# A change to a kernel

A Trainium2 kernel in raw Bass for eight cores. Each change is traced through the code before it is run; then its result is given, and at the end why.

## The inputs

From the reference program:

~~~python
kernel_name = 'mk_seq_postln_d1_jaxref_2048_d8f579'
~~~

The reference program's inputs, by name, type and shape, before any split over the cores:

~~~text
L0_attn_x: float32 [2, 4096, 2048]
L0_attn_wq_down: float32 [1536, 2048]
L0_attn_wq_up: float32 [2048, 1536]
L0_attn_wq_rope: float32 [1024, 1536]
L0_attn_q_norm_w: float32 [1536]
L0_attn_wkv_down: float32 [512, 2048]
L0_attn_kv_norm_w: float32 [512]
L0_attn_wkv_up: float32 [4096, 512]
L0_attn_wk_rope: float32 [64, 2048]
L0_attn_wo: float32 [2048, 2048]
L0_ffn_router_weight: float32 [8, 2048]
L0_ffn_sh_gate: float32 [8192, 2048]
L0_ffn_sh_up: float32 [8192, 2048]
L0_ffn_sh_down: float32 [2048, 8192]
L0_ffn_r_gate: float32 [1024, 2048]
L0_ffn_r_up: float32 [1024, 2048]
L0_ffn_r_down: float32 [2048, 1024]
~~~

## The kernel

This version passes the check below. Parts that the changes do not touch are left out, as marked.

~~~python
import numpy as np
import ml_dtypes
from contextlib import ExitStack
import concourse.bass as bass
import concourse.mybir as mybir
from concourse.bass_utils import run_bass_kernel_spmd
F32 = mybir.dt.float32
BF16 = mybir.dt.bfloat16
AX = mybir.AxisListType.X
AF = mybir.ActivationFunctionType
ALU = mybir.AluOpType
NH, DN, DR, DV = 16, 128, 64, 128
QR, KVR, D = 1536, 512, 2048
S = 4096
TOK = 1024
EPS_RMS, EPS_LN = 1e-6, 1e-5
SCALE = float(1.0 / np.sqrt(DN + DR))
PI = float(np.pi)
LN1E4 = float(np.log(10000.0))
NDC = D // 128
NRC = QR // 128
NKC = KVR // 128
NGI = 72
NGR = NGI // 8
class Sem:
    __slots__ = ("h", "n")
    def __init__(self, nc, st, name):
        self.h = st.enter_context(nc.semaphore(name))
        self.n = 0
    def inc(self, inst, k=1):
        inst.then_inc(self.h, k)
        self.n += k
    def wait(self, eng):
        if self.n:
            eng.wait_ge(self.h, self.n)
class Tokens:
    def __init__(self, nc, st):
        self.nc, self.st = nc, st
        self.held = {}
    def counter(self, name):
        return Sem(self.nc, self.st, name)
    def done(self, sem_, inst, k=1):
        sem_.inc(inst, k)
        return (sem_, sem_.n)
    def need(self, eng, *tokens):
        for tok in tokens:
            if tok is None:
                continue
            key = (id(eng), id(tok[0]))
            if self.held.get(key, 0) < tok[1]:
                self.held[key] = tok[1]
                eng.wait_ge(tok[0].h, tok[1])
def emit_pro(nc, tk, at, PS, kvc, kr, xb, wkd, wqd, wqu, wqr, knw, qnw, pos,
             qspn, qspp):
    ten, vec, sca, gps, syn = nc.tensor, nc.vector, nc.scalar, nc.gpsimd, nc.sync
    need, done = tk.need, tk.done
    NB, NT = S // 512, S // 128
    X = [at(f"X{i}", [128, NDC * 512], BF16, 40 + 16 * i) for i in range(3)]
    WKD = at("WKD", [128, NDC * 576], BF16, 88)
    WQD = at("WQD", [128, 3 * NDC * 512], BF16, 106)
    qcT = at("qcT", [128, NRC * TOK], BF16, 154)
    wbk = at("wbk", [128, KVR], F32, 178)
    wbq = at("wbq", [128, QR], F32, 180)
    cst = [at(f"cst{i}", [128, KVR], BF16, o) for i, o in
           enumerate((186, 187, 203, 204, 205))]
    kt1 = at("kt1", [128, 256], F32, 188)
    kt2 = at("kt2", [128, 256], F32, 189)
    kst = [at(f"kst{i}", [128, 512], BF16, 190 + i) for i in range(2)]
    CT = at("CT", [128, NT * 32], F32, 192)
    ST = at("ST", [128, NT * 32], F32, 196)
    qst = at("qst", [128, QR], BF16, 200)
    smalls = at("smalls", [128, 224], F32, 206)
    kpos, fi, ifa, ifb, ssk, rk = (smalls[:, 32 * k:32 * k + 32]
                                   for k in range(6))
    ssq, rq = smalls[:, 192:200], smalls[:, 200:208]
    ang, tbo, tbf = (at(f"tb{i}", [128, 1024], F32, 154 + 4 * i)
                     for i in range(3))
    tbk = at("tbk", [128, 1024], mybir.dt.int32, 166)
    c_pe, c_act, c_dve, c_pool = (tk.counter(f"p_{e}")
                                  for e in ("pe", "act", "dve", "pool"))
    d_in = [tk.counter(f"d_in{i}") for i in range(3)]
    d_wk = [tk.counter(f"d_wkd{i}") for i in range(4)]
    d_x0 = [tk.counter(f"d_x0{i}") for i in range(4)]
    d_x = [tk.counter(f"d_x{i}") for i in range(3)]
    d_wq = [tk.counter(f"d_wq{i}") for i in range(3)]
    d_ct = [tk.counter(f"d_ct{i}") for i in range(len(cst))]
    d_kt = [tk.counter(f"d_kt{i}") for i in range(2)]
    d_qt = tk.counter("d_qt")
    d_wr = [tk.counter(f"d_wr{i}") for i in range(2)]
    d_wu = [tk.counter(f"d_wu{i}") for i in range(4)]
    d_rt = [tk.counter(f"d_rt{i}") for i in range(8)]
    d_rs = tk.counter("d_rs")
    d_qs = [tk.counter(f"d_qs{i}") for i in range(4)]
    def pe(inst):
        return done(c_pe, inst)
    def act(inst):
        return done(c_act, inst)
    def dve(inst):
        return done(c_dve, inst)
    def pool(inst):
        return done(c_pool, inst)
    def bank(b, a=0, w=512):
        return PS[:, b * 512 + a:b * 512 + a + w]
    pos_in = done(d_in[0], syn.dma_start(kpos, pos), 16)
    wk_in, x0_in, x_in, wq_in = [], [], {}, []
    def load_x(kb, *after):
        need(gps, *after)
        x_in[kb] = done(d_x[kb % 3], gps.dma_start(
            X[kb % 3][:].rearrange("p (c t) -> p c t", c=NDC),
            xb[kb].rearrange("c p t -> p c t")), 16)
    def load_wq(s, *after):
        need(gps, *after)
        wq_in.append(done(d_wq[s], gps.dma_start(
            WQD[:, s * 8192:(s + 1) * 8192].rearrange("p (c r) -> p c r",
                                                      c=NDC),
            wqd[s].rearrange("c p r -> p c r")), 16))
    for c in range(4):
        if c > 1:
            need(gps, x0_in[c - 2])
        wk_in.append(done(d_wk[c], gps.dma_start(
            WKD[:, c * 2304:(c + 1) * 2304].rearrange("p (c r) -> p c r", c=4),
            wkd[4 * c:4 * c + 4].rearrange("c p r -> p c r")), 16))
        x0_in.append(done(d_x0[c], gps.dma_start(
            X[0][:, c * 2048:(c + 1) * 2048].rearrange("p (c t) -> p c t",
                                                       c=4),
            xb[0, 4 * c:4 * c + 4].rearrange("c p t -> p c t")), 16))
    need(syn, x0_in[0])
    wbk_in = done(d_in[1], syn.dma_start(
        wbk[:], knw.partition_broadcast(128)), 16)
    t = pool(gps.iota(fi, [[1, 32]], channel_multiplier=0,
                      allow_small_or_imprecise_dtypes=True))
    need(gps, t)
    for i in range(2):
        zero_in = pool(gps.memset(kst[i][:], 0.0))
    load_x(1, x0_in[2])
    load_x(2, x0_in[3])
    load_wq(0, x_in[1])
    load_wq(1, x_in[2])
    load_wq(2, wq_in[0])
    need(syn, x_in[1])
    wbq_in = done(d_in[2], syn.dma_start(
        wbq[:], qnw.partition_broadcast(128)), 16)
    c_hi = float(np.float32(LN1E4 / 32.0))
    c_lo = LN1E4 / 32.0 - c_hi
    need(vec, t)
    dve(vec.tensor_scalar(ifa, fi, -c_hi, 0.0, ALU.mult, ALU.add))
    t = dve(vec.tensor_scalar(ifb, fi, -c_lo, 0.0, ALU.mult, ALU.add))
    need(vec, t)
    t = dve(vec.tensor_tensor(ifa, ifa, ifb, ALU.add))
    need(sca, t)
    t = act(sca.activation(ifb, ifa, AF.Exp))
    need(vec, t, pos_in)
# ... lines 153 to 184 left out
    free = {}
    x_used = {}
    rotated = [None]
    ct_done, kt_done, qt_done = [None] * len(cst), [None] * 2, None
    def kv_mm(kb, i, dc, b, kb_, ko):
        xs = X[kb % 3][:, dc * 512 + i * 128:dc * 512 + i * 128 + 128]
        ten.matmul(bank(b), xs, WKD[:, dc * 576:dc * 576 + 512],
                   start=(dc == 0), stop=(dc == NDC - 1))
        return ten.matmul(bank(kb_, ko, 64), xs,
                          WKD[:, dc * 576 + 512:dc * 576 + 576],
                          start=(dc == 0), stop=(dc == NDC - 1))
    def scale_of(r, ss, n, after):
        need(vec, after)
        t = dve(vec.tensor_scalar(r, ss, 1.0 / n, EPS_RMS, ALU.mult, ALU.add))
        need(sca, t)
        t = act(sca.activation(r, r, AF.Sqrt))
        need(vec, t)
        return dve(vec.reciprocal(r, r))
    def kv_norm(n, b, t):
# ... lines 204 to 212 left out
        ct_done[s] = done(d_ct[s], syn.dma_start(
            kvc[:].rearrange("p (c t) -> p c t", c=NKC)
            [:, :, n * 128:(n + 1) * 128], cst[s][:], transpose=True), 16)
    def rotate(src, n, cs, sn, t1, t2, dst, after):
        s4 = src.rearrange("p n (h f) -> p n h f", h=2)
        need(vec, after, rotated[0], *tab_in)
        dve(vec.tensor_tensor(
            t1.rearrange("p (n h f) -> p n h f", h=2, f=32), s4, cs, ALU.mult))
# ... lines 221 to 230 left out
        return t, rotated[0]
    def k_rope(kb, src, after, banks):
        s = kb % 2
        need(vec, kt_done[s], zero_in)
        c4 = CT[:, kb * 128:kb * 128 + 128].rearrange("p (n f) -> p n f", f=32)
        s4 = ST[:, kb * 128:kb * 128 + 128].rearrange("p (n f) -> p n f", f=32)
        t, t2 = rotate(
            src, 4, c4.unsqueeze(2).to_broadcast([128, 4, 2, 32]), s4,
            kt1[:], kt2[:],
            kst[s][:].rearrange("p (n f) -> p n f", f=128), after)
        for b in banks:
            free[b] = t
        need(syn, t2)
        kt_done[s] = done(d_kt[s], syn.dma_start(
            kr[:, kb * 512:kb * 512 + 512].rearrange("k (b q) -> k b q", b=4),
            kst[s][:].rearrange("q (b k) -> q b k", b=4), transpose=True), 16)
    def q_slab(kb, s, b):
        need(ten, wq_in[s], free.get(b))
        for dc in range(NDC):
            mm = ten.matmul(
                bank(b), X[kb % 3][:, dc * 512:dc * 512 + 128],
                WQD[:, s * 8192 + dc * 512:s * 8192 + dc * 512 + 512],
                start=(dc == 0), stop=(dc == NDC - 1))
        x_used[kb] = pe(mm)
    def q_norm(kb, b):
        nonlocal qt_done
        src = bank(b, 0, QR)
        need(sca, x_used[kb], qt_done)
        t = act(sca.activation(qst[:], src, AF.Square,
                               accum_out=ssq[:, kb:kb + 1]))
        t = scale_of(rq[:, kb:kb + 1], ssq[:, kb:kb + 1], QR, t)
        need(vec, t, wbq_in)
        t = dve(vec.scalar_tensor_tensor(
            qst[:], src, rq[:, kb:kb + 1], wbq[:], ALU.mult, ALU.mult))
        free[b] = free[b + 1] = free[b + 2] = t
        need(syn, t)
        qt_done = done(d_qt, syn.dma_start(
            qcT[:].rearrange("p (c t) -> p c t", c=NRC)
            [:, :, kb * 128:(kb + 1) * 128], qst[:], transpose=True), 16)
    def q_down(kb):
        for s in range(3):
            q_slab(kb, s, s)
        q_norm(kb, 0)
    for c in range(4):
        need(ten, wk_in[c], x0_in[c])
        for i in range(4):
            for dc in range(4 * c, 4 * c + 4):
                mm = kv_mm(0, i, dc, i, 4 + i, 0)
            if c == 3:
                kv_norm(i, i, pe(mm))
    t = (c_pe, c_pe.n)
    k_rope(0, PS[:, 2048:4096].rearrange("p (n f) -> p n f", f=512)
           [:, :, 0:64], t, (4, 5, 6, 7))
    def kv_tile(kb, i):
        n = kb * 4 + i
        b, kb_ = 3 + n % 2, 5 + kb % 2
        need(ten, x_in[kb], free.get(b), free.get(kb_) if i == 0 else None)
        for dc in range(NDC):
            mm = kv_mm(kb, i, dc, b, kb_, i * 64)
        t = x_used[kb] = pe(mm)
        kv_norm(n, b, t)
        if i == 3:
            k_rope(kb, bank(kb_, 0, 256).rearrange("p (n f) -> p n f", f=64),
                   t, (kb_,))
    for kb in range(1, 3):
        for i in range(4):
            kv_tile(kb, i)
    for s in range(3):
        q_slab(0, s, s)
        q_slab(1, s, 3 + s)
    load_x(3, x_used[0])
    load_x(4, x_used[1])
    q_norm(0, 0)
    q_norm(1, 3)
    q_down(2)
    load_x(5, x_used[2])
    for kb in range(3, NB):
        kv_tile(kb, 0)
        q_down(kb)
        for i in range(1, 4):
            kv_tile(kb, i)
        if kb + 3 < NB:
            load_x(kb + 3, x_used[kb])
    kv_in = [*ct_done, *kt_done]
    WR = [at(f"WR{i}", [128, NRC * 512], BF16, o) for i, o in
          enumerate((72, 40))]
    WU = [at(f"WU{i}", [128, NRC * 512], BF16, o) for i, o in
          enumerate((56, 88, 124, 136))]
    qt1 = at("qt1", [128, 1024], F32, 148)
    qt2 = at("qt2", [128, 1024], F32, 52)
    rst = [at(f"rst{i}", [128, 1024], BF16, 100 + 2 * i) for i in range(8)]
    rT = [at(f"rT{i}", [128, 1024], BF16, o) for i, o in
          enumerate((*range(178, 192, 2), 84))]
    qns = [at(f"qns{i}", [128, 512], BF16, 68 + i) for i in range(4)]
    wr_in, wu_in = [], []
    for i in range(2):
        need(gps, x_used[NB - 3 + i])
        wr_in.append(done(d_wr[i], gps.dma_start(
            WR[i][:].rearrange("p (c r) -> p c r", c=NRC),
            wqr[i].rearrange("c p r -> p c r")), 16))
    for g in range(4):
        need(gps, x_used[NB - 1])
        wu_in.append(done(d_wu[g], gps.dma_start(
            WU[g][:].rearrange("p (c r) -> p c r", c=NRC),
            wqu[g].rearrange("c p r -> p c r")), 16))
    rt_done, qs_done = [], [None] * 4
    need(syn, *kv_in)
    for i in range(8):
        b = i % 2 * 2
        need(ten, free.get(b), free.get(b + 1), qt_done, *wr_in)
        for s in range(2):
            for rc in range(NRC):
                mm = ten.matmul(
                    bank(b + s), qcT[:, rc * TOK + i * 128:
                                     rc * TOK + i * 128 + 128],
                    WR[s][:, rc * 512:rc * 512 + 512],
                    start=(rc == 0), stop=(rc == NRC - 1))
        t = pe(mm)
        c1 = CT[:, i * 128:i * 128 + 32].unsqueeze(1)
        s1 = ST[:, i * 128:i * 128 + 32].unsqueeze(1)
# ... lines 351 to 357 left out
        rt_done.append(done(d_rt[i], syn.dma_start(
            rT[i][:].rearrange("k (b q) -> k b q", b=8),
            rst[i][:].rearrange("q (b k) -> q b k", b=8), transpose=True), 16))
    rope_done = t2
    n = 0
    for h in range(NH):
        for tt in range(2):
            b, u = 4 + n % 4, n % 4
            n += 1
            need(ten, wu_in[h // 4], free.get(b))
            for rc in range(NRC):
                mm = ten.matmul(
                    bank(b), WU[h // 4][:, rc * 512 + h % 4 * 128:
                                        rc * 512 + h % 4 * 128 + 128],
                    qcT[:, rc * TOK + tt * 512:rc * TOK + tt * 512 + 512],
                    start=(rc == 0), stop=(rc == NRC - 1))
            need(sca, pe(mm), qs_done[u])
            free[b] = act(sca.activation(qns[u][:], bank(b), AF.Copy))
            need(syn, free[b])
            qs_done[u] = done(d_qs[u], syn.dma_start(
                qspn[h, :, tt * 512:tt * 512 + 512], qns[u][:]), 16)
            if 4 <= n < 12:
                i = n - 4
# ... lines 381 to 385 left out
    return {"kv": kv_in, "q": [*qs_done, rs_done, rope_done], "bank": free,
            "x": x_used[NB - 1], "qt": qt_done, "rope": rope_done, "rt": rt_done}
def emit_attn(nc, tk, at, PS, kvc, kr, qspn, qspp, wku, msk, OH,
              rdy):
    ten, vec, sca, gps, syn = nc.tensor, nc.vector, nc.scalar, nc.gpsimd, nc.sync
    need, done = tk.need, tk.done
    VH = [at(f"VH{i}", [128, S], BF16, 72 + 8 * i) for i in range(3)]
    NKB = 12
    KB = at("KB", [128, NKB * 512], BF16, 104)
# ... lines 395 to 398 left out
    P = [at(f"P{i}", [128, 1024], BF16, o) for i, o in
         enumerate((*range(96, 104, 2), *range(172, 192, 2)))]
    NP = len(P)
    qn = [at(f"qnC{i}", [128, TOK], BF16, 192 + 2 * i) for i in range(2)]
# ... lines 403 to 412 left out
    idi = at("idi", [128, 128], F32, 207)
    c_pe, c_act, c_dve, c_pool = (tk.counter(f"a_{e}")
                                  for e in ("pe", "act", "dve", "pool"))
    d_msk = tk.counter("d_msk")
    d_q = [tk.counter(f"d_q{i}") for i in range(2)]
    d_wk = [tk.counter(f"d_wk{i}") for i in range(2)]
    d_tp = [tk.counter(f"d_tp{t}") for t in range(9)]
    def pe(inst):
        return done(c_pe, inst)
    def act(inst):
        return done(c_act, inst)
    def dve(inst):
        return done(c_dve, inst)
    def pool(inst):
        return done(c_pool, inst)
    blocks = []
# ... lines 429 to 431 left out
    NB = len(blocks)
# ... lines 433 to 435 left out
    wk_in, wk_used = {}, {}
    q_in, s_end = {}, {}
    k_in, v_in = {}, {}
    bank = rdy["bank"]
    s_free = [max(bank[2 * i], bank[2 * i + 1], key=lambda t: t[1])
              for i in range(3)]
    f_free = [bank[6], bank[7]]
# ... lines 443 to 446 left out
    pt_in = {}
    pv_used = {}
    o_in = {}
    n_blk = [0]
    def load_wk(g):
        need(gps, wk_used.get(g - 2))
        wk_in[g] = done(d_wk[g % 2], gps.dma_start(
            wkg[g % 2][:].rearrange("p (c o) -> p c o", c=NKC),
            wku_r[:, :, g * 512:(g + 1) * 512]), 16)
    def load_q(h):
        u = h % 2
        need(syn, s_end.get(h - 2))
        done(d_q[u], syn.dma_start(qn[u][:], qspn[h]), 16)
        q_in[h] = done(d_q[u], syn.dma_start(qp[u][0:64, :], qspp[h // 2, h % 2 * 64:h % 2 * 64 + 64]), 16)
    def fbank(f):
        return PS[:, 3072 + f * 512:3584 + f * 512]
    def fill_bank():
        f_last[0] = 1 if pv_left[0] else 1 - f_last[0]
        return f_last[0]
    def kslot(h, blk):
        n = (h * 8 + 7 - blk) % NKB
        return KB[:, n * 512:(n + 1) * 512]
    def evict(on_act, dst, src, tok):
        if on_act:
            need(sca, tok)
            return act(sca.activation(dst, src, AF.Copy))
        need(vec, tok)
        return dve(vec.tensor_copy(dst, src))
    def k_job(h, j, on_act=True):
        f = fill_bank()
        g, hh, blk = h // 2, h % 2, 7 - j
# ... lines 478 to 484 left out
        wk_used[g] = pe(mm)
        f_free[f] = evict(on_act, kslot(h, blk), fbank(f), wk_used[g])
        k_in.setdefault(h, {})[on_act] = f_free[f]
    def vslot(g, kc):
        return VH[(2 * g + kc // 16) % 3][:, kc % 16 * 256:kc % 16 * 256 + 256]
    def v_job(g, i, on_act=True):
        f = fill_bank()
        need(ten, f_free[f], wk_in[g])
# ... lines 493 to 499 left out
        wk_used[g] = pe(mm)
        o = i % 8 * 512
        f_free[f] = evict(on_act, VH[(2 * g + i // 8) % 3][:, o:o + 512],
                          fbank(f), wk_used[g])
        v_in.setdefault(g, {})[on_act] = f_free[f]
    def pv_chunk(h, t0, c):
        Pt = PtA if t0 == 1 else PtB
        lo = max(t0, c + 1) - t0
        if c == 0:
            pv_left[0] = 1
            need(ten, f_free[0], *v_in[h // 2].values(),
                 *(pt_in[(h, t)] for t in range(t0, t0 + 4)))
        for kc in range(4 * c, 4 * c + 4):
            mm = ten.matmul(
                fbank(0)[:, lo * 128:512],
                vslot(h // 2, kc)[:, (h % 2) * 128:(h % 2) * 128 + 128],
                Pt[:, kc * 512 + lo * 128:kc * 512 + 512],
                start=(kc == 0), stop=(kc == 4 * t0 + 11))
        pv_used[(h, t0, c)] = pe(mm)
        if c == t0 + 2:
            pv_left[0] = int(t0 == 5)
            o = h * TOK + (t0 - 1) * 128
            f_free[0] = o_in[(h, t0)] = evict(
                False, OH[:, o:o + 512], fbank(0), pv_used[(h, t0, c)])
    def col(a, h, b, e=1):
        o = (h % 2) * NB + b
        return a[:, o:o + e]
# ... lines 527 to 529 left out
    def s_block(h, b):
# ... lines 531 to 535 left out
        B = PS[:, w3 * 1024:w3 * 1024 + w]
# ... lines 537 to 563 left out
    def exp_block(h, b, w3, pr, B, s_in, nm_in):
# ... lines 565 to 567 left out
        need(sca, s_in, nm_in, p_free[pr])
        s_free[w3] = sum_in[(h, b)] = act(sca.activation(
            P[pr][:, 0:w], B, AF.Exp, bias=col(nm, h, b), scale=SCALE,
            accum_out=col(ssum, h, b)))
        bs = cols_of[t]
        if b == bs[-1] and len(bs) > 1:
            fs_in[(h, t)] = act(sca.activation(
                col(fs, h, bs[0], len(bs)), col(nm, h, bs[0], len(bs)),
                AF.Exp, bias=col(nm, h, b), scale=-1.0))
    def finish(h, t):
        bs = cols_of[t]
        o = (h % 2) * 8 + t - 1
        r = rt[:, o:o + 1]
        if len(bs) > 1:
            need(vec, sum_in[(h, bs[-1])], fs_in[(h, t)])
            tt = dve(vec.scalar_tensor_tensor(
                jnk[:, 0:len(bs)], col(fs, h, bs[0], len(bs)), 1.0,
                col(ssum, h, bs[0], len(bs)), ALU.mult, ALU.mult,
                accum_out=tot[:, o:o + 1]))
            need(vec, tt)
            r_in = dve(vec.reciprocal(r, tot[:, o:o + 1]))
        else:
            need(vec, sum_in[(h, bs[0])])
            r_in = dve(vec.reciprocal(r, col(ssum, h, bs[0])))
        for b in bs:
            w = blocks[b][2]
            pr = ring_of[(h, b)]
            need(gps, r_in)
            p_in = pool(gps.tensor_scalar(
                P[pr][:, 0:w], P[pr][:, 0:w], r,
                col(fs, h, b) if len(bs) > 1 else 1.0, ALU.mult, ALU.mult))
            to_turn.append((h, b, pr, p_in))
    def turn_blocks():
        while to_turn:
            h, b, pr, p_in = to_turn[0]
            t, off, w = blocks[b]
            t0 = 1 if t < 5 else 5
            freed = (h - 1, t0, (off + w) // 512 - 1)
            if h > 0 and freed not in pv_used:
                return
            to_turn.pop(0)
            Pt = (PtA if t < 5 else PtB)[:].rearrange("k (c q) -> k c q",
                                                      q=512)
            need(syn, p_in, pv_used.get(freed))
            pt_in[(h, t)] = done(d_tp[t], syn.dma_start(
                Pt[:, off // 128:(off + w) // 128,
                   (t - t0) * 128:(t - t0) * 128 + 128],
                P[pr][:, 0:w].rearrange("q (c k) -> q c k", k=128),
                transpose=True), 16)
            if b == cols_of[t][-1]:
                for i in cols_of[t]:
                    p_free[ring_of[(h, i)]] = pt_in[(h, t)]
                    n_free[ring_of[(h, i)]] = 0
    load_wk(0)
    load_wk(1)
    need(gps, rdy["qt"])
    msk_in = done(d_msk, gps.dma_start(mskb[:], msk), 16)
    t = pool(gps.iota(idi[:], [[1, 128]], channel_multiplier=-1,
                      allow_small_or_imprecise_dtypes=True))
    need(vec, t, rdy["qt"])
    idb_in = dve(vec.tensor_scalar(idb[:], idi[:], 0.0, 1.0, ALU.is_equal,
                                   ALU.mult))
    need(gps, t, rdy["rope"])
    for i in range(2):
        zero_in = pool(gps.memset(qp[i][64:128, :], 0.0))
    need(syn, *rdy["q"])
    load_q(0)
# ... lines 635 to 639 left out
    for h in range(NH):
        jobs = []
        last = h == NH - 1
        if h > 0:
            b0, step, a0 = (2, 1.2, 18) if last else (3.5, 1.55, 16.5)
            jobs += [(b0 + step * c, pv_chunk, (h - 1, 5, c))
                     for c in range(8)]
            jobs += [(a0 + 1.2 * c, pv_chunk, (h - 1, 1, c))
                     for c in range(4)]
        if not last:
            for j, p in enumerate((0, 2, 8, 11, 15.5, 20, 24.5, 28.5)):
                jobs.append((p, k_job, (h + 1, j)))
        if h == 0:
            jobs += [(1 + 2.1 * i, v_job, (0, i))
                     for i in range(16)]
        elif not last:
            g = (h + 1) // 2
            for i in range(8):
# ... lines 658 to 661 left out
        for b in range(NB):
            now = []
            while jobs and jobs[0][0] <= unit:
                now.append(jobs.pop(0))
            now.sort(key=lambda x: x[1] is pv_chunk)
            if now and now[0][1] is not pv_chunk:
                _, fn, a = now.pop(0)
                fn(*a)
            if held:
                exp_block(*held.pop())
            for _, fn, a in now:
                fn(*a)
            held.append(s_block(h, b))
            t, off, w = blocks[b]
            unit += w // 512
            if late and late[0][0] <= h * NB + b:
                finish(*late.pop(0)[1:])
            turn_blocks()
            if b == cols_of[t][-1]:
                late.append((h * NB + b + 2, h, t))
            if b == 3 and h >= 1 and h + 1 < NH:
                load_q(h + 1)
            if b == 8 and h % 2 == 1 and h // 2 + 2 < NH // 2:
                load_wk(h // 2 + 2)
        for _, fn, a in jobs:
            fn(*a)
        if last:
            exp_block(*held.pop())
            for _, *a in late:
                finish(*a)
            turn_blocks()
        if h == NH - 2:
            yield {"kv_used": wk_used[NH // 2 - 1], "s14": s_end[h]}
    for c in range(8):
        pv_chunk(NH - 1, 5, c)
    res = {"pvb": {c: pv_used[(NH - 1, 5, c)] for c in range(8)},
           "ob": o_in[(NH - 1, 5)], "s15": s_end[NH - 1],
           "s_free": s_free, "f_free": f_free}
    yield res
    for c in range(4):
        pv_chunk(NH - 1, 1, c)
    res["pva"] = pv_used[(NH - 1, 1, 3)]
    res["oa"] = o_in[(NH - 1, 1)]
    yield res
def emit_tail(nc, tk, at, PS, xr, wo_, rw, wgu, wdn, out_, OH, attn):
    ten, vec, sca, gps, syn = nc.tensor, nc.vector, nc.scalar, nc.gpsimd, nc.sync
    need, done = tk.need, tk.done
    NT = TOK // 128
    xs = [at(f"xs{i}", [128, D], F32, o) for i, o in
          enumerate((104, 144, 152, 160, 112, 120, 128, 136))]
    x1T = at("x1T", [128, NDC * TOK], BF16, 168)
    W0 = at("W0", [128, 16384], BF16, 0)
    W1 = at("W1", [128, 16384], BF16, 72)
    stg = [at(f"stg{i}", [128, D], BF16, 32 + 4 * i) for i in range(2)]
    rwt = [stg[i][:].bitcast(F32) for i in range(2)]
    gs = [at(f"gs{i}", [128, 512], BF16, 200 + i) for i in range(2)]
    small = at("small", [128, 448], F32, 202.75)
    names = (("stats", 24), ("mv", 2), ("sdv", 1), ("rst", 1), ("nmr", 1),
             ("lg", 8), ("lgh", 8), ("tmk", 8), ("m1", 1), ("m2", 1),
             ("cmb", 1))
    part, o = {}, 0
    for name, k in names:
        part[name] = small[:, o:o + k * NT]
        o += k * NT
    stats, mv, sdv, rst, nmr, lg, lgh, tmk, m1, m2, cmb = (
        part[name] for name, _ in names)
    pg = [PS[:, 2048 + k * 512:2560 + k * 512] for k in range(2)]
    pu = [PS[:, 3072 + k * 512:3584 + k * 512] for k in range(2)]
    pd = [PS[:, k * 512:(k + 1) * 512] for k in range(4)]
    c_pe, c_act, c_dve = (tk.counter(f"c_{e}") for e in ("pe", "act", "dve"))
    d_xs = [tk.counter(f"d_xs{i}") for i in range(2 * NT)]
    d_wo = [tk.counter(f"d_wo{i}") for i in range(4)]
    d_tr = [tk.counter(f"d_tr{i}") for i in range(2)]
    d_gu = [tk.counter(f"d_gu{i}") for i in range(4)]
    d_wd = [tk.counter(f"d_wd{i}") for i in range(4)]
    d_rw = [tk.counter(f"d_rw{i}") for i in range(2)]
    d_out = tk.counter("d_out")
    def pe(inst):
        return done(c_pe, inst)
    def act(inst):
        return done(c_act, inst)
    def dve(inst):
        return done(c_dve, inst)
    def xtile(i, a=0, b=D):
        return xs[i][:, a:b]
    pd_free = [None] * 4
    n_pd = [0]
    def next_pd():
        k = n_pd[0] % 4
        n_pd[0] += 1
        need(ten, pd_free[k])
        return k
    def row_stats(i, db, after):
        need(vec, after)
        return dve(vec.bn_stats(
            stats[:, i * 24 + db * 6:i * 24 + db * 6 + 6],
            xtile(i, db * 512, db * 512 + 512)))
    def row_norm(i, after):
        need(vec, after)
        t = dve(vec.bn_aggr(mv[:, 2 * i:2 * i + 2],
                            stats[:, i * 24:i * 24 + 24]))
# ... lines 763 to 770 left out
        return dve(vec.tensor_scalar(nmr[:, i:i + 1], mv[:, 2 * i:2 * i + 1],
                                     rst[:, i:i + 1], -1.0, ALU.mult, ALU.mult))
    wo_used = [None] * 4
    tr_done = [None] * 2
    x1T_in = [None] * NT
    x1_in = [None] * NT
    x1T3 = x1T[:].rearrange("p (c t) -> p c t", c=NDC)
    def x1_tile(i, after):
        t = row_norm(i, after)
        s = i % 2
        need(vec, tr_done[s])
        t2 = dve(vec.tensor_scalar(stg[s][:], xtile(i), mv[:, 2 * i:2 * i + 1],
                                   rst[:, i:i + 1], ALU.subtract, ALU.mult))
        need(syn, t2)
        tr_done[s] = done(d_tr[s], syn.dma_start(
            x1T3[:, :, i * 128:(i + 1) * 128], stg[s][:], transpose=True), 16)
        x1T_in[i] = tr_done[s]
        need(sca, t, t2)
        x1_in[i] = act(sca.activation(xtile(i), xtile(i), AF.Identity,
                                      bias=nmr[:, i:i + 1],
                                      scale=rst[:, i:i + 1]))
    def wo_slab(db):
        return (W0 if db < 2 else W1)[:, db % 2 * 8192:db % 2 * 8192 + 8192]
    wo_in, xs_in = {}, {}
    def load_wo(db, *after):
        need(gps, *after)
        wo_in[db] = done(d_wo[db], gps.dma_start(
            wo_slab(db).rearrange("p (h c) -> p h c", h=NH),
            wo_[db].rearrange("h p c -> p h c")), 16)
    def load_x(eng, half, i, *after):
        need(eng, *after)
        a, b = half * 1024, half * 1024 + 1024
        xs_in[(i, half)] = done(d_xs[2 * i + half], eng.dma_start(
            xtile(i, a, b), xr[i * 128:(i + 1) * 128, a:b]), 16)
    def project(i, db):
        need(ten, wo_in[db])
        k = next_pd()
        for h in range(NH):
            mm = ten.matmul(
                pd[k], OH[:, h * TOK + i * 128:h * TOK + i * 128 + 128],
                wo_slab(db)[:, h * 512:h * 512 + 512],
                start=(h == 0), stop=(h == NH - 1))
        wo_used[db] = t = pe(mm)
        need(vec, t, xs_in[(i, db // 2)])
        xd = xtile(i, db * 512, db * 512 + 512)
        pd_free[k] = dve(vec.tensor_tensor(xd, xd, pd[k], ALU.add))
        t = row_stats(i, db, pd_free[k])
        if db == 3:
            x1_tile(i, t)
    a = next(attn)
    load_wo(0, a["kv_used"])
    load_x(syn, 0, 4, a["s14"])
    a = next(attn)
    load_x(sca, 0, 5, a["pvb"][0])
    load_x(sca, 0, 6, a["pvb"][2])
    load_x(sca, 0, 7, a["pvb"][4])
    load_x(syn, 0, 0, a["s15"])
    load_x(syn, 0, 1, a["pvb"][6])
    load_wo(1)
    load_wo(2, a["pvb"][7])
    pd_free[0] = pd_free[1] = a["s_free"][0]
    pd_free[2] = pd_free[3] = a["s_free"][1]
    need(ten, a["ob"])
    for db in (0, 1):
        for i in (4, 5, 6, 7):
            project(i, db)
    a = next(attn)
    load_wo(3, a["pva"])
    load_x(syn, 0, 2, a["pva"])
    load_x(syn, 0, 3)
    for i in (4, 5, 6, 7, 0, 1, 2, 3):
        load_x(syn, 1, i)
    pg_free = [a["s_free"][2]] * 2
    pu_free = list(a["f_free"])
    need(ten, a["oa"])
    for db in (0, 1):
        for i in range(4):
            project(i, db)
    for db in (2, 3):
        for i in (4, 5, 6, 7, 0, 1, 2, 3):
            project(i, db)
    gu_in = {}
    gu_used = {}
    wd_in = {}
    wd_used = {}
    def gu(gi):
        s = gi % 4
        return W0[:, s * 4096:(s + 1) * 4096]
    def wd(u):
        s = u % 4
        return W1[:, s * 4096:(s + 1) * 4096]
    def load_gu(gi):
        need(gps, wo_used[1] if gi < 4 else gu_used[gi - 4])
        gu_in[gi] = done(d_gu[gi % 4], gps.dma_start(gu(gi), wgu[gi]), 16)
    def load_wd(u):
        need(gps, wo_used[2] if u < 2 else wo_used[3] if u < 4
             else wd_used[u - 4])
        wd_in[u] = done(d_wd[u % 4], gps.dma_start(wd(u), wdn[u]), 16)
    for gi in range(4):
        load_gu(gi)
    for u in range(4):
        load_wd(u)
    n_step = [0]
    gs_free = [None] * 2
    h_in = {}
    h_used = [None] * 2
    def gate_up(gi, tt):
        w = n_step[0] % 2
        n_step[0] += 1
        need(ten, gu_in[gi], *x1T_in[tt * 4:tt * 4 + 4])
        wt = gu(gi)
        toks = []
        for half, (bank_, free) in enumerate(((pg[w], pg_free),
                                              (pu[w], pu_free))):
            need(ten, free[w])
            for dc in range(NDC):
                mm = ten.matmul(
                    bank_, wt[:, half * 2048 + dc * 128:
                                 half * 2048 + dc * 128 + 128],
                    x1T[:, dc * TOK + tt * 512:dc * TOK + tt * 512 + 512],
                    start=(dc == 0), stop=(dc == NDC - 1))
            toks.append(pe(mm))
        gu_used[gi] = toks[1]
        need(sca, toks[0], gs_free[w])
        pg_free[w] = act(sca.activation(gs[w][:], pg[w], AF.Silu))
        b, ic = (gi // 8) % 2, gi % 8
        if ic == 0:
            need(vec, h_used[b])
        need(vec, toks[1], pg_free[w])
        o = b * 8192 + ic * TOK + tt * 512
        pu_free[w] = dve(vec.tensor_tensor(OH[:, o:o + 512], gs[w][:],
                                           pu[w], ALU.mult))
        gs_free[w] = pu_free[w]
        h_in[(gi // 8, tt)] = pu_free[w]
    def down_block(g, i, db):
        b = g % 2
        k = next_pd()
        need(ten, wd_in[g * 4 + db], h_in[(g, i // 4)])
        wt = wd(g * 4 + db)
        for ic in range(8):
            o = b * 8192 + ic * TOK + i * 128
            mm = ten.matmul(pd[k], OH[:, o:o + 128],
                            wt[:, ic * 512:ic * 512 + 512],
                            start=(ic == 0), stop=(ic == 7))
        t = pe(mm)
        wd_used[g * 4 + db] = t
        h_used[b] = t
        need(vec, t, x1_in[i])
        xd = xtile(i, db * 512, db * 512 + 512)
        if g < NGR - 1:
            pd_free[k] = dve(vec.tensor_tensor(xd, xd, pd[k], ALU.add))
        else:
            pd_free[k] = dve(vec.scalar_tensor_tensor(
                xd, pd[k], cmb[:, i:i + 1], xd, ALU.mult, ALU.add))
        return pd_free[k]
    def down(g):
        for db in range(4):
            for i in range(NT):
                down_block(g, i, db)
            load_wd((g + 1) * 4 + db)
    rw_used = [None] * 2
    rw_in = [None] * 2
    N_LG = 128
    def load_rw(r):
        if r >= 16:
            return
        e, half = r // 2, r % 2
        need(syn, rw_used[half], tr_done[half])
        src = rw[e:e + 1, half * 1024:half * 1024 + 1024]
        rw_in[half] = done(d_rw[half], syn.dma_start(
            rwt[half], src.partition_broadcast(128)), 16)
    def logits_part(n):
        r, i = n // 8, n % 8
        e, half = r // 2, r % 2
        q = i * 8 + e
        need(vec, rw_in[half], x1_in[i])
        dst = (lgh if half == 0 else lg)[:, q:q + 1]
        jk = PS[:, (n % 2) * 1024:(n % 2) * 1024 + 1024]
        need(vec, pd_free[2 * (n % 2)], pd_free[2 * (n % 2) + 1])
        t = dve(vec.scalar_tensor_tensor(
            jk, xtile(i, half * 1024, half * 1024 + 1024), 1.0, rwt[half],
            ALU.mult, ALU.mult, accum_out=dst))
        pd_free[2 * (n % 2)] = pd_free[2 * (n % 2) + 1] = t
        rw_used[half] = t
        if i == 7:
            load_rw(r + 2)
    def comb():
# ... lines 958 to 973 left out
        need(sca, t)
        t = act(sca.activation(m2, m2, AF.Exp))
        need(vec, t)
        t = dve(vec.tensor_scalar(m1, m2, 1.0, 0.0, ALU.add, ALU.add))
        need(vec, t)
        t = dve(vec.reciprocal(m1, m1))
        need(vec, t)
        t = dve(vec.tensor_tensor(m2, m2, m1, ALU.mult))
        need(vec, t)
        cmb_in = dve(vec.tensor_tensor(cmb, m1, m2, ALU.add))
        need(vec, cmb_in)
    steps = [(gi, tt) for tt in (1, 0) for gi in range(4)]
    steps += [(gi, tt) for gi in range(4, NGI) for tt in (1, 0)]
    n_lg = 0
    for gi, tt in steps:
        gate_up(gi, tt)
        if tt == 0 and gi + 4 < NGI:
            load_gu(gi + 4)
        if (gi, tt) == (1, 0):
            load_rw(0)
            load_rw(1)
        for _ in range(5 if gi >= 4 else 0):
            if n_lg < N_LG:
                logits_part(n_lg)
                n_lg += 1
        if (gi, tt) == (15, 0):
            while n_lg < N_LG:
                logits_part(n_lg)
                n_lg += 1
            comb()
            down(0)
        if tt == 1 and gi >= 16 and gi % 8 == 0:
            down(gi // 8 - 1)
    g = NGR - 1
    for i in range(NT):
        for db in range(4):
            t = row_stats(i, db, down_block(g, i, db))
        t = row_norm(i, t)
        need(sca, t)
        t = act(sca.activation(xtile(i), xtile(i), AF.Identity,
# ... lines 1014 to 1018 left out
def build_nc():
    nc = bass.Bass("TRN2", target_bir_lowering=False)
    def din(name, shape):
        return nc.dram_tensor(name, shape, F32, kind="ExternalInput").ap()
# ... lines 1023 to 1025 left out
    wqr = din("wqr", [2, NRC, 128, 512])
    qnw = din("qnw", [1, QR])
    wkd = din("wkd", [NDC, 128, KVR + DR])
    knw = din("knw", [1, KVR])
    wku = din("wku", [KVR, NH * 256])
    xr = din("xr", [TOK, D])
    wo_ = din("wo", [4, NH, 128, 512])
    rw = din("rw", [8, D])
    wgu = din("wgu", [NGI, 128, 2 * NDC * 128])
# ... lines 1035 to 1037 left out
    out_ = nc.dram_tensor("out", [TOK, D], F32, kind="ExternalOutput").ap()
    qspn = nc.dram_tensor("qspn", [NH, 128, TOK], BF16, kind="Internal").ap()
    qspp = nc.dram_tensor("qspp", [NH // 2, 128, TOK], BF16,
                          kind="Internal").ap()
    st = ExitStack()
    with st:
        base0 = -(-nc.sbuf_base // 32) * 32
        def at(name, shape, dt, kb):
            return nc.alloc_sbuf_tensor_at(name, shape, dt,
                                           offset=base0 + int(kb * 1024))
        PS = st.enter_context(nc.psum_tensor("PS", [128, 4096], F32))
        kvc = at("kvc", [128, NKC * S], BF16, 0)
        kr = at("kr", [128, S], BF16, 32)
        OH = at("OH", [128, NH * TOK], BF16, 40)
        tk = Tokens(nc, st)
        rdy = emit_pro(nc, tk, at, PS, kvc, kr, xb, wkd, wqd, wqu, wqr, knw,
                       qnw, pos, qspn, qspp)
        attn = emit_attn(nc, tk, at, PS, kvc, kr, qspn, qspp, wku, msk, OH,
                         rdy)
        emit_tail(nc, tk, at, PS, xr, wo_, rw, wgu, wdn, out_, OH, attn)
    return nc
def _halves(n):
    p = np.concatenate([np.arange(0, 64, 2), np.arange(1, 64, 2)])
    return np.concatenate([h * 64 + p for h in range(n)])
def _wku_perm():
    idx = []
    for g in range(NH // 2):
        h0, h1 = 2 * g, 2 * g + 1
        idx += [np.arange(h0 * 256, h0 * 256 + 128),
                np.arange(h1 * 256, h1 * 256 + 128),
                np.arange(h0 * 256 + 128, h0 * 256 + 256),
                np.arange(h1 * 256 + 128, h1 * 256 + 256)]
    return np.concatenate(idx)
def _gate_up(gate, up):
    def blocks(w):
        n = w.shape[0] // 128
        return w.reshape(n, 128, NDC, 128).transpose(0, 3, 2, 1)
    return np.stack([blocks(gate), blocks(up)], axis=2)
def _slabs(w, n):
    o, i = w.shape
    return np.ascontiguousarray(
        w.T.reshape(i // 128, 128, n, o // n).transpose(2, 0, 1, 3))
def kernel(**inp):
# ... lines 1081 to 1086 left out
    wdn = wdn.reshape(4, 512, NGR, 8, 128).transpose(2, 0, 4, 3, 1)
    wo = f32("attn_wo").reshape(4, 512, NH, 128).transpose(0, 2, 3, 1)
    wkd = np.concatenate([f32("attn_wkv_down"),
                          f32("attn_wk_rope")[_halves(1)]])
    shared = {
        "wqd": _slabs(f32("attn_wq_down"), 3),
        "wqu": _slabs(f32("attn_wq_up"), 4),
        "wqr": _slabs(f32("attn_wq_rope")[_halves(NH)], 2),
        "qnw": f32("attn_q_norm_w").reshape(1, QR),
        "wkd": _slabs(wkd, 1)[0],
        "knw": f32("attn_kv_norm_w").reshape(1, KVR),
# ... lines 1098 to 1105 left out
    for core in range(8):
# ... lines 1107 to 1124 left out
    res = run_bass_kernel_spmd(nc, in_maps, core_ids=list(range(8)))
    full = np.zeros((2, S, D), dtype=np.float32)
    for core in range(8):
# ... lines 1128 to 1131 left out
~~~

## The check

Each version is built for the chip and then run in the instruction-level simulator with its race detector on. The run must end, and the outputs must be finite and agree with the reference within bounds. A version can fail by a data race, a semaphore race, a deadlock, NaN or inf, wrong values, a read of memory that it has not written, or a refusal by the build. The simulator fills memory that was never written with NaN and refuses most reads of bytes that still belong to an earlier tile.

## Change 1, to the kernel above

~~~diff
--- before.py
+++ after.py
@@ -68,7 +68,8 @@
     kst = [at(f"kst{i}", [128, 512], BF16, 190 + i) for i in range(2)]
     CT = at("CT", [128, NT * 32], F32, 192)
     ST = at("ST", [128, NT * 32], F32, 196)
-    qst = at("qst", [128, QR], BF16, 200)
+    qsts = {0: at("qst", [128, QR], BF16, 200),
+            1: kvc[:, 2048:2048 + QR], 2: kvc[:, S + 2048:S + 2048 + QR]}
     smalls = at("smalls", [128, 224], F32, 206)
     kpos, fi, ifa, ifb, ssk, rk = (smalls[:, 32 * k:32 * k + 32]
                                    for k in range(6))
@@ -114,6 +115,11 @@
             WQD[:, s * 8192:(s + 1) * 8192].rearrange("p (c r) -> p c r",
                                                       c=NDC),
             wqd[s].rearrange("c p r -> p c r")), 16))
+    t = pool(gps.iota(fi, [[1, 32]], channel_multiplier=0,
+                      allow_small_or_imprecise_dtypes=True))
+    need(gps, t)
+    for i in range(2):
+        zero_in = pool(gps.memset(kst[i][:], 0.0))
     for c in range(4):
         if c > 1:
             need(gps, x0_in[c - 2])
@@ -127,11 +133,6 @@
     need(syn, x0_in[0])
     wbk_in = done(d_in[1], syn.dma_start(
         wbk[:], knw.partition_broadcast(128)), 16)
-    t = pool(gps.iota(fi, [[1, 32]], channel_multiplier=0,
-                      allow_small_or_imprecise_dtypes=True))
-    need(gps, t)
-    for i in range(2):
-        zero_in = pool(gps.memset(kst[i][:], 0.0))
     load_x(1, x0_in[2])
     load_x(2, x0_in[3])
     load_wq(0, x_in[1])
@@ -255,7 +256,8 @@
     def q_norm(kb, b):
         nonlocal qt_done
         src = bank(b, 0, QR)
-        need(sca, x_used[kb], qt_done)
+        qst = qsts.get(kb, qsts[0])
+        need(sca, x_used[kb], qt_done if kb > 2 else None)
         t = act(sca.activation(qst[:], src, AF.Square,
                                accum_out=ssq[:, kb:kb + 1]))
         t = scale_of(rq[:, kb:kb + 1], ssq[:, kb:kb + 1], QR, t)
@@ -299,11 +301,11 @@
         q_slab(0, s, s)
         q_slab(1, s, 3 + s)
     load_x(3, x_used[0])
-    load_x(4, x_used[1])
+    load_x(4, x_used[1], x_in[3])
     q_norm(0, 0)
     q_norm(1, 3)
     q_down(2)
-    load_x(5, x_used[2])
+    load_x(5, x_used[2], x_in[4])
     for kb in range(3, NB):
         kv_tile(kb, 0)
         q_down(kb)
@@ -681,6 +683,9 @@
                 late.append((h * NB + b + 2, h, t))
             if b == 3 and h >= 1 and h + 1 < NH:
                 load_q(h + 1)
+            if last and b in (5, 8, 11, 14):
+                yield {"kv_used": wk_used[NH // 2 - 1], "s14": s_end[h - 1],
+                       "pt14": pt_in[(h - 1, 1)]}
             if b == 8 and h % 2 == 1 and h // 2 + 2 < NH // 2:
                 load_wk(h // 2 + 2)
         for _, fn, a in jobs:
@@ -690,13 +695,13 @@
             for _, *a in late:
                 finish(*a)
             turn_blocks()
-        if h == NH - 2:
-            yield {"kv_used": wk_used[NH // 2 - 1], "s14": s_end[h]}
+    res = {"s15": s_end[NH - 1], "s_free": s_free, "f_free": f_free,
+           "o14": o_in[(NH - 2, 1)]}
+    yield res
     for c in range(8):
         pv_chunk(NH - 1, 5, c)
-    res = {"pvb": {c: pv_used[(NH - 1, 5, c)] for c in range(8)},
-           "ob": o_in[(NH - 1, 5)], "s15": s_end[NH - 1],
-           "s_free": s_free, "f_free": f_free}
+    res["pvb"] = {c: pv_used[(NH - 1, 5, c)] for c in range(8)}
+    res["ob"] = o_in[(NH - 1, 5)]
     yield res
     for c in range(4):
         pv_chunk(NH - 1, 1, c)
@@ -708,7 +713,7 @@
     need, done = tk.need, tk.done
     NT = TOK // 128
     xs = [at(f"xs{i}", [128, D], F32, o) for i, o in
-          enumerate((104, 144, 152, 160, 112, 120, 128, 136))]
+          enumerate((136, 144, 152, 160, 112, 104, 120, 128))]
     x1T = at("x1T", [128, NDC * TOK], BF16, 168)
     W0 = at("W0", [128, 16384], BF16, 0)
     W1 = at("W1", [128, 16384], BF16, 72)
@@ -730,7 +735,7 @@
     pd = [PS[:, k * 512:(k + 1) * 512] for k in range(4)]
     c_pe, c_act, c_dve = (tk.counter(f"c_{e}") for e in ("pe", "act", "dve"))
     d_xs = [tk.counter(f"d_xs{i}") for i in range(2 * NT)]
-    d_wo = [tk.counter(f"d_wo{i}") for i in range(4)]
+    d_wo = [tk.counter(f"d_wo{i}") for i in range(5)]
     d_tr = [tk.counter(f"d_tr{i}") for i in range(2)]
     d_gu = [tk.counter(f"d_gu{i}") for i in range(4)]
     d_wd = [tk.counter(f"d_wd{i}") for i in range(4)]
@@ -792,24 +797,25 @@
     def wo_slab(db):
         return (W0 if db < 2 else W1)[:, db % 2 * 8192:db % 2 * 8192 + 8192]
     wo_in, xs_in = {}, {}
-    def load_wo(db, *after):
+    def load_wo(db, *after, h0=0, h1=NH, sem_=None):
         need(gps, *after)
-        wo_in[db] = done(d_wo[db], gps.dma_start(
-            wo_slab(db).rearrange("p (h c) -> p h c", h=NH),
-            wo_[db].rearrange("h p c -> p h c")), 16)
+        wo_in[db] = done(sem_ or d_wo[db], gps.dma_start(
+            wo_slab(db)[:, h0 * 512:h1 * 512].rearrange(
+                "p (h c) -> p h c", c=512),
+            wo_[db, h0:h1].rearrange("h p c -> p h c")), 16)
     def load_x(eng, half, i, *after):
         need(eng, *after)
         a, b = half * 1024, half * 1024 + 1024
         xs_in[(i, half)] = done(d_xs[2 * i + half], eng.dma_start(
             xtile(i, a, b), xr[i * 128:(i + 1) * 128, a:b]), 16)
-    def project(i, db):
-        need(ten, wo_in[db])
-        k = next_pd()
-        for h in range(NH):
+    def project_heads(i, db, k, heads):
+        for h in heads:
             mm = ten.matmul(
                 pd[k], OH[:, h * TOK + i * 128:h * TOK + i * 128 + 128],
                 wo_slab(db)[:, h * 512:h * 512 + 512],
                 start=(h == 0), stop=(h == NH - 1))
+        return mm
+    def add_rows(i, db, k, mm):
         wo_used[db] = t = pe(mm)
         need(vec, t, xs_in[(i, db // 2)])
         xd = xtile(i, db * 512, db * 512 + 512)
@@ -817,36 +823,49 @@
         t = row_stats(i, db, pd_free[k])
         if db == 3:
             x1_tile(i, t)
+    def project(i, db):
+        k = next_pd()
+        add_rows(i, db, k, project_heads(i, db, k, range(NH)))
+    for n in range(4):
+        a = next(attn)
+        load_wo(0, a["kv_used"], h0=2 * n, h1=2 * n + 2)
+    half_in = wo_in[0]
     a = next(attn)
-    load_wo(0, a["kv_used"])
-    load_x(syn, 0, 4, a["s14"])
-    a = next(attn)
-    load_x(sca, 0, 5, a["pvb"][0])
-    load_x(sca, 0, 6, a["pvb"][2])
-    load_x(sca, 0, 7, a["pvb"][4])
-    load_x(syn, 0, 0, a["s15"])
-    load_x(syn, 0, 1, a["pvb"][6])
-    load_wo(1)
-    load_wo(2, a["pvb"][7])
+    load_wo(0, h0=8, sem_=d_wo[4])
+    load_x(sca, 0, 4, a["s15"])
+    load_x(sca, 0, 5)
     pd_free[0] = pd_free[1] = a["s_free"][0]
     pd_free[2] = pd_free[3] = a["s_free"][1]
-    need(ten, a["ob"])
-    for db in (0, 1):
-        for i in (4, 5, 6, 7):
-            project(i, db)
+    need(ten, a["o14"], half_in)
+    first = [(i, next_pd()) for i in (4, 5, 6, 7)]
+    for i, k in first:
+        project_heads(i, 0, k, range(8))
     a = next(attn)
-    load_wo(3, a["pva"])
-    load_x(syn, 0, 2, a["pva"])
-    load_x(syn, 0, 3)
+    load_x(sca, 0, 6, a["pvb"][0])
+    load_x(sca, 0, 7, a["pvb"][2])
+    load_x(sca, 0, 0, a["pvb"][4])
+    load_x(sca, 0, 1, a["pvb"][6])
+    load_wo(1)
+    need(ten, a["ob"], wo_in[0])
+    for i, k in first:
+        add_rows(i, 0, k, project_heads(i, 0, k, range(8, NH)))
+    a = next(attn)
+    load_wo(2, a["pva"])
+    load_wo(3)
+    load_x(sca, 0, 2, a["pva"])
+    load_x(sca, 0, 3)
     for i in (4, 5, 6, 7, 0, 1, 2, 3):
-        load_x(syn, 1, i)
+        load_x(syn, 1, i, a["pva"])
     pg_free = [a["s_free"][2]] * 2
     pu_free = list(a["f_free"])
     need(ten, a["oa"])
-    for db in (0, 1):
-        for i in range(4):
-            project(i, db)
+    for i in range(4):
+        project(i, 0)
+    need(ten, wo_in[1])
+    for i in (4, 5, 6, 7, 0, 1, 2, 3):
+        project(i, 1)
     for db in (2, 3):
+        need(ten, wo_in[db])
         for i in (4, 5, 6, 7, 0, 1, 2, 3):
             project(i, db)
     gu_in = {}
@@ -868,8 +887,6 @@
         wd_in[u] = done(d_wd[u % 4], gps.dma_start(wd(u), wdn[u]), 16)
     for gi in range(4):
         load_gu(gi)
-    for u in range(4):
-        load_wd(u)
     n_step = [0]
     gs_free = [None] * 2
     h_in = {}
@@ -989,10 +1006,12 @@
         gate_up(gi, tt)
         if tt == 0 and gi + 4 < NGI:
             load_gu(gi + 4)
-        if (gi, tt) == (1, 0):
+        if tt == 0 and gi < 4:
+            load_wd(gi)
+        if (gi, tt) == (0, 0):
             load_rw(0)
             load_rw(1)
-        for _ in range(5 if gi >= 4 else 0):
+        for _ in range(5 if tt == 0 and gi > 0 or gi >= 4 else 0):
             if n_lg < N_LG:
                 logits_part(n_lg)
                 n_lg += 1
~~~

### Trace

1. Diff by hunk:
 - `qsts` adds two staging views inside `kvc`, columns 2048..3583 and 6144..7679.
 - The `fi` iota and `kst` memsets move ahead of the first gps loads.
 - `q_norm` picks its stage and waits on `qt_done` only for kb>2.
 - `load_x(4)` and `load_x(5)` gain waits.
 - Attention yields at b=5,8,11,14 of head 15, then before the last pv chunks.
 - `xs` offsets are permuted, and `d_wo` has 5 counters.
 - `load_wo` takes head ranges, and `project` is split in two.
 - The x loads change queue and wait, wo 2 and 3 load after `pva`, and the waits on `wo_in` move.
 - `load_wd(0..3)`, `load_rw` and the logits are rescheduled.

2. Early gps code. `fi` is smalls columns 32..63, while the `pos` DMA writes columns 0..31. `kst` occupies 190..192 KB, and the gps loads write X, WKD and WQD below 154. Nothing between the iota and `need(vec, t)` reassigns `t`. `zero_in` is still the last memset token. This closes.

3. Stage bytes. `kvc` rows are four chunks of 4096 columns; tile n writes columns c*4096+n*128. Stage 1 covers tokens 2048..3583 of chunk 0, so tiles 16..27. Stage 2 covers the same tiles in chunk 1. Tiles 0..15 end at column 2047 of each chunk and stay clear. Both views are 1536 bf16 wide and start at bytes 4096 and 12288. A slice of an access pattern can be sliced again, as with `mv[:, 2 * i:2 * i + 1]`. Nothing needs `kvc` content there before tile 16, and `Square` followed by `scalar_tensor_tensor` writes a stage before its DMA reads it.

4. Can tile 16's transpose into `kvc` land while the stage 1 or 2 DMA is still reading? Both are on syn, and the Trainium skill's DMA page says that two DMAs through the same engine are not ordered, so queue order does not close this. The q DMAs for kb 0, 1, 2 bring `d_qt` to 48. `q_norm(3)` has `need(sca, x_used[3], qt_done)`, a wait for 48, and `q_down(3)` is emitted before `kv_tile(4, 0)`, which is n=16. Part of `kv_norm` is left out. Its printed helper `scale_of` passes through sca (`act(sca.activation(r, r, AF.Sqrt))`) before the reciprocal. If the hidden part normalises by it, the DMA is behind the sca wait. The hidden use is not certain, though the name and the `ssk`, `rk` columns fit.

5. Is `d_qt` ambiguous with three DMAs in flight? The only wait is for 48, the sum of all three, and the fourth DMA is issued only after sca passed it. No intermediate value is waited on. Stage 0's reuse at kb=3 is covered by the same wait. Later kb values wait for 64, 80 and so on with one DMA outstanding, and `ten` waits for 128. All transposes here stay on syn, so there is one transpose stream.

6. `load_x(4, x_used[1], x_in[3])`: `x_in[3]` is issued just before on gps and depends on `x_used[0]`, already emitted on PE. No cycle. `x_in[4]` is the same case.

7. Generator order. The tail calls next four times, then once for `o14`, once for `pvb`, once for `pva`. The block list is partly left out, but 36 units of 512 columns with blocks of at most 1024 give at least 18 blocks, so b=14 exists. `pt_in[(14, 1)]` must exist at b=5. The last tiles of head 14 enter `late` with +2 and finish in the first trips of head 15. Their `freed` keys name head 13, whose chunks ran during head 14 (last position 20.1). `s_end[14]` exists as well. `o_in[(14, 1)]` is set by chunk c=3 at 21.6, inside head 15.

8. Early wo load. `W0` is 0..32 KB, exactly `kvc`. Its readers in attention are `k_job` and `v_job`; the last are for g=7, in head 14, as leftovers run at that head's end. `wk_used[7]` is their last PE token, and no such job is queued in head 15. The four loads write heads 0..7, 4096 columns, and raise `d_wo[0]` to 64. Only `half_in`, 64, is waited on. Heads 8..15 use `d_wo[4]`, 16, waited on by `need(ten, a["ob"], wo_in[0])`. A `Sem` is truthy, so `sem_ or d_wo[db]` selects correctly.

9. First half matmuls. They use pd 0..3, banks 0..3. `next_pd` waits for the `s_free[0]` and `s_free[1]` tokens, the final exps, all emitted before the fifth yield. Each group starts at h=0 in its own bank and stops at h=15. The pv chunks in between write bank 6. The PSUM page allows groups in separate banks to stay open together. OH for heads 0..7 was written by DVE evictions earlier than `o14`, on the same counter.

10. Are the new `xs` places free? KB is 104..116. Head 15 uses slots 120..127 mod 12 = 0..7, bytes 104..112. xs4 at 112 and xs5 at 104 both follow `s15`, later than head 14's scores and `wk_used[7]`. Pt placement is left out, so the passing waits serve as evidence: bytes 120 were released by `pvb[0]`, 128 by `pvb[2]`, 136 by `pvb[4]`, 144 by `pvb[6]`, 152 and 160 by `pva`. The new order is xs6=120 with `pvb[0]`, xs7=128 with `pvb[2]`, xs0=136 with `pvb[4]`, xs1=144 with `pvb[6]`, xs2 and xs3 with `pva`. Each address keeps its release. Upper halves follow `pva` explicitly on syn.

11. Removed wait in `project`. Slab 0 is covered in step 8, slab 1 by `need(ten, wo_in[1])`, slabs 2 and 3 by `need(ten, wo_in[db])`. Slab 2 over VH moves from `pvb[7]` to `pva`, which is later. Slab 3 follows on the same gps wait. Each row tile still meets db 0,1,2,3 in order, so stats are complete at db 3. Rows 0..3 start after `need(ten, a["oa"])`.

12. Could the sca waits on `pvb` lock up? Those chunks need P blocks whose exps precede them on sca and gps scalings already emitted. PE waits on no later sca work there. `add_rows` waits on DVE for its own matmuls and for x loads released by PE work already issued. No cycle.

13. `load_wd(0..3)` runs at (gi,0), after `load_gu(gi+4)`, whose `gu_used` token is already emitted. `down(0)` at (15,0) finds all four. The slot guards `wo_used[2]` and `wo_used[3]` are unchanged.

14. Logits begin at (1,0), after `load_rw(0)` and `load_rw(1)` at (0,0). Those wait on `tr_done[half]`, final for `stg`. n=7 issues `load_rw(2)` before n=16 needs it. Banks 0..3 are guarded both ways by `pd_free`. Every `x1_in[i]` is set already.

15. One extra semaphore keeps the total near 100. No printed line shows a fault. The riskiest access is tile 16's transpose over the `kvc` staging bytes. It is closed by the `qt_done` wait for 48 in `q_norm(3)` together with the sca hop of `scale_of`. The forecast is a pass, with the remainder on left-out lines.

Verdict before the run: it passes the check (chance of passing: 87 in 100).

### Result

The version passed the check. It also gave the right result on a Trainium2 chip.

## Why change 1 passed

A near version failed with a data race:

~~~text
RaceCondition: Single-core race (core 0)
WRITE(xs6_3137) without proper synchronization with prior op READ(PtB_3153) which is PE instruction #5553, but this WRITE is only synchronized with PE instructions through #5520. The current op is SDMA packets on HWDGE queue of SP (qSPDynamicHW) engines 0,1,2,3,4,5,6,7,8,9,10,11,12,13,14,15 (#453 on engine 0).
Prior Instruction I-12022 :  PE Matmult out=[dt.float32@PS_set+3072:[[4096, 128], [1, 512]]] in=[dt.bfloat16@PtB_3153_set:[[16384, 128], [1, 512]], dt.bfloat16@VH2_3149_set+128:[[4096, 128], [1, 128]]] start_tensor_calc=True stop_tensor_calc=False tile_size=(128, 128) tile_position=(0, 0) 
[cut]
~~~

From that version to this one:

~~~diff
--- before.py
+++ after.py
@@ -856,5 +856,5 @@
     load_x(sca, 0, 3)
     for i in (4, 5, 6, 7, 0, 1, 2, 3):
-        load_x(syn, 1, i)
+        load_x(syn, 1, i, a["pva"])
     pg_free = [a["s_free"][2]] * 2
     pu_free = list(a["f_free"])
~~~

The change takes the lower-half loads of tiles 2 and 3 off syn. Before it, `load_x(syn, 0, 2, a["pva"])` stood ahead of the upper-half loop, so the bare `load_x(syn, 1, i)` inherited its wait. Now those loads run on `sca`, whose waits do not hold syn. The line that keeps the pass right is `load_x(syn, 1, i, a["pva"])`.

The near version lacks exactly that argument. Its message names an SP-queue write to `xs6`, synchronized with PE only through #5520, while PE instruction #5553 reads `PtB`. The printed operands (`start_tensor_calc=True`, `VH2` at +128, 512 columns, `PtB` at offset 0) fit the kc = 0 matmul of `pv_chunk(15, 5, 0)`. The upper half of `xs6` covers 124 to 128 KB. `PtB`'s placement is left out, so its start near 124 KB is likely rather than printed.

`pva` is the token of chunk c=3 of the last `pv_chunk` group, later on PE's counter than every `pvb` chunk, so the wait covers both groups. The rule comes from the message: a DMA write must be ordered after the PE read of the same bytes. The architecture page adds that engines have separate instruction streams and meet only through semaphores, so a wait on one does not hold another.

The trace in hindsight. The forecast was right. Step 10 decided it: "Upper halves follow `pva` explicitly on syn" is the guard whose absence makes the near version race. The step did not say that the old implicit syn wait had moved to `sca`, which is why the argument is needed.

Step 4 rested on the left-out part of `kv_norm`, step 7 on the left-out block order, and step 10 on unseen `Pt` placement. The pass settles these for the checker; the chip's right result supports them without proving every ordering.

To carry over. When DMA loads move from one issuing queue to another, list the later loads on the old queue that relied on the moved loads' waits, and check that each still stands behind a wait on that queue that covers the last reader of the bytes it overwrites.
